# A change to a kernel

A Trainium2 kernel in raw Bass. Each change is traced through the code before it is run; then its result is given, and at the end why.

## The inputs

From the reference program:

~~~python
kernel_name = 'mk_adaln_ffn_d2_seqx_r4_a27a66'
~~~

The reference program's inputs, by name, type and shape:

~~~text
x: float32 [32, 64, 1024]
cond_128: float32 [32, 128]
fside_S_0: float32 [64]
L0_cond_weight: float32 [64, 16, 9]
L0_cond_c_weight: float32 [64, 128]
L0_ffn_w_up_codes: int32 [2818048]
L0_ffn_w_up_absmax: float32 [44032]
L0_ffn_b_up: float32 [2752]
L0_ffn_w_up_lora_a: float32 [1024, 16]
L0_ffn_w_up_lora_b: float32 [16, 2752]
L0_ffn_w_down_codes: int32 [2818048]
L0_ffn_w_down_absmax: float32 [44032]
L0_ffn_b_down: float32 [1024]
L0_ffn_w_down_lora_a: float32 [2752, 16]
L0_ffn_w_down_lora_b: float32 [16, 1024]
L1_cond_W0: float32 [128, 128]
L1_cond_b0: float32 [128]
L1_cond_W1: float32 [128, 128]
L1_cond_b1: float32 [128]
L1_cond_W2: float32 [128, 8]
L1_cond_b2: float32 [8]
L1_cond_weight: float32 [8, 64, 64, 1]
L1_cond_bias_k: float32 [8, 64]
L1_ffn_gate_w: float32 [8, 1024]
L1_ffn_gate_b: float32 [8]
L1_ffn_expert_w: float32 [8, 1024, 1024]
L1_ffn_expert_b: float32 [8, 1024]
~~~

## The kernel

This version passes the check below. Parts that the changes do not touch are left out, as marked.

~~~python
from contextlib import ExitStack
import concourse.bass as bass
import numpy as np
from concourse import mybir
F32 = mybir.dt.float32
F32R = mybir.dt.float32r
BF16 = mybir.dt.bfloat16
I32 = mybir.dt.int32
U32 = mybir.dt.uint32
ALU = mybir.AluOpType
ACT = mybir.ActivationFunctionType
AX = mybir.AxisListType
P = 128
B, CH, L = 32, 64, 1024
GROUPS, TAPS = 4, 9
GC = CH // GROUPS
J = P // GC
MB = L // J + 1
N = B * CH
HID = 2752
NT = -(-HID // P)
UNITS = NT // 2
# ... lines 23 to 27 left out
KT = L // P
R = 16
RS = 32
RK = 3 * RS
E = 8
TILES = N // P
CT = TILES // NC
LATE = 24
FIRST = 21
GQ = 32
ST = P
TABLES = 8
# ... lines 40 to 46 stand in the diff
                0.24611230194568634, 0.33791524171829224, 0.44070982933044434, 0.5626170039176941,
                0.7229568362236023, 1.0], np.float32)
def nf4_terms():
    f, terms = NF4.astype(np.float64), []
# ... lines 51 to 61 left out
def wait(eng, sem, value):
    if isinstance(value, int) and value <= 0:
        return
    eng.wait_ge(sem, value)
def rounds(eng, n, last=False):
    yield 0
    with eng.Fori(1, n - last) as i:
        yield i
    if last:
        yield n - 1
def program(nc, x_nat, x_conv, toep, cond_t, ctx_w_t, chan_bias, codes_up, codes_dn, am_up, am_dn, bias_up,
# ... lines 73 to 76 left out
    ctx = ExitStack()
    with ctx:
        def sem(name):
            return ctx.enter_context(nc.semaphore(name))
        def sb(stack, name, shape, dt=F32):
            return stack.enter_context(nc.sbuf_tensor(name, shape, dt))
        bd_dram = nc.dram_tensor("batch_kernels", (B, CH, CH), F32, kind="Internal").ap()
        x1_dram = nc.dram_tensor("x1_parts", (NC, KT, P, 2 * CHUNK), F32, kind="Internal").ap()
        z_dram = nc.dram_tensor("z_rows", (N, L), F32, kind="Internal").ap()
        x_dram = nc.dram_tensor("x_rows", (N, L), F32, kind="Internal").ap()
        ident = sb(ctx, "ident", [P, P])
        ones = sb(ctx, "ones", [P, P])
# ... lines 89 to 95 stand in the diff
        stage1 = sb(conv, "stage1", [P, KT, 2, CHUNK], F32R)
        stage2 = sb(conv, "stage2", [P, KT, 2, CHUNK], F32R)
        conv.close()
        acc = sb(late, "acc", [P, TILES, L])
# ... lines 100 to 129 left out
        hl = sb(late, "hl", [P, 4, CHUNK], F32R)
        dyn = ExitStack()
        z32 = sb(dyn, "z32", [P, 2, L])
        bdg = sb(dyn, "bdg", [P, TILES, P])
# ... lines 134 to 139 stand in the diff
        sb(tail, "gts_too", [P, KT, GQ])
        cta = sb(tail, "cta", [P, P])
        w0s = sb(tail, "w0s", [P, P])
        w1s = sb(tail, "w1s", [P, P])
# ... lines 144 to 146 left out
        b2s = sb(tail, "b2s", [1, E])
        kernb = sb(tail, "kernb", [E, P])
# ... lines 149 to 163 left out
        moe = ExitStack()
# ... lines 165 to 174 left out
        before = sb(moe, "before", [P, E, E])
# ... lines 176 to 179 left out
        oh = sb(moe, "oh", [P, TILES, E], BF16)
        ohs = sb(moe, "ohs", [P, E])
        tri_b = sb(moe, "tri_b", [P, P], BF16)
        ones_b = sb(moe, "ones_b", [P, P], BF16)
        iota_b = sb(moe, "iota_b", [P, P], BF16)
        more = sb(moe, "more", [P, E, TILES])
# ... lines 186 to 190 left out
        sloti = sb(moe, "sloti", [P, 3, TILES], I32)
        slotp = sb(moe, "slotp", [P, 2, TILES])
        atrow = sb(moe, "atrow", [P, TILES, P], BF16)
        attile = sb(moe, "attile", [P, TILES, SC], BF16)
        atcol = sb(moe, "atcol", [P, TILES, 2, SC], BF16)
        empty = sb(moe, "empty", [P, SC])
        upper = sb(moe, "upper", [P, SC])
        table = sb(moe, "table", [P, SC], I32)
        past = sb(moe, "past", [P, NSP, E])
        etf = sb(moe, "etf", [P, NSP])
        eti = sb(moe, "eti", [P, NSP], I32)
        side = sb(moe, "side", [P, NSP], I32)
        sidef = sb(moe, "sidef", [P, NSP])
        loaded = sb(moe, "loaded", [P, 2, NSP])
        loads = sb(moe, "loads", [P, 2, NSP], I32)
        through = sb(moe, "through", [P, E], I32)
        zidx = sb(moe, "zidx", [P, 4], I32)
        xidx = sb(moe, "xidx", [P, 4], I32)
        xg = sb(moe, "xg", [P, 4, L])
        zg = sb(moe, "zg", [P, 4, L])
        moe.close()
        pair = [ctx.enter_context(nc.psum_tensor(f"pair{i}", [P, 1024], F32)) for i in range(4)]
        bank = [pair[i // 2][:, i % 2 * 512:(i % 2 + 1) * 512] for i in range(8)]
        ident_ready, ones_ready = sem("ident_ready"), sem("ones_ready")
        mlp_const, kerns_in, ffn_const = sem("mlp_const"), sem("kerns_in"), sem("ffn_const")
        mlp_mm, mlp_act, mlp_dve, att_ready = sem("mlp_mm"), sem("mlp_act"), sem("mlp_dve"), sem("att_ready")
        agg_mm, agg_ready, aggs_stored, bdg_zero = sem("agg_mm"), sem("agg_ready"), sem("aggs_stored"), sem("bdg_zero")
        aggb_mm, aggb_ready = sem("aggb_mm"), sem("aggb_ready")
        ctx_const, ctx_mm, ctx_split, mask_ready, ctxd_ready, tz_in = (sem(n) for n in (
            "ctx_const", "ctx_mm", "ctx_split", "mask_ready", "ctxd_ready", "tz_in"))
        xcv_in = [sem(f"xcv_in{i}") for i in range(4)]
        conv_mm, x1h_ready, x1l_ready = sem("conv_mm"), sem("x1h_ready"), sem("x1l_ready")
        x1_stored = [sem(f"x1_stored{i}") for i in range(NC)]
        acc_in = [sem(f"acc_in{i}") for i in range(NC)]
        codes_in = [sem(f"codes_in{i}") for i in range(2)]
        lora_in, lora_split, lora_high_ready, lora_ready = (sem(n) for n in (
            "lora_in", "lora_split", "lora_high_ready", "lora_ready"))
        am_in = sem("am_in")
        head_ready, term_ready, term_added, scaled, ab_mm, w_ready, wh_ready, wl_ready = (sem(n) for n in (
            "head_ready", "term_ready", "term_added", "scaled", "ab_mm", "w_ready", "wh_ready", "wl_ready"))
        x1_in = [sem(f"x1_in{i}") for i in range(KT)]
        x1_used = sem("x1_used")
        up_mm, relu_done, hh_ready, hl_ready = sem("up_mm"), sem("relu_done"), sem("hh_ready"), sem("hl_ready")
        dn_mm, acc_added = sem("dn_mm"), sem("acc_added")
        bdg_in = sem("bdg_in")
# ... lines 236 to 241 stand in the diff
        iotas, route_const, route_dve, route_mm, row_ready, slot_mm, table_ready, tiles_ready = (sem(n) for n in (
            "iotas", "route_const", "route_dve", "route_mm", "row_ready", "slot_mm", "table_ready", "tiles_ready"))
        zidx_ready, xidx_ready = sem("zidx_ready"), sem("xidx_ready")
        zg_in = [sem(f"zg_in{i}") for i in range(4)]
        xg_in = [sem(f"xg_in{i}") for i in range(4)]
        xb_in = [sem(f"xb_in{i}") for i in range(4)]
        wraw_in = [[sem(f"wraw_in{b}{i}") for i in range(KT)] for b in range(2)]
        whr_ready, wlr_ready, chunk_mm = sem("whr_ready"), sem("wlr_ready"), sem("chunk_mm")
        tr_mm, zth_ready, ztl_ready, y_ready = sem("tr_mm"), sem("zth_ready"), sem("ztl_ready"), sem("y_ready")
        out_done = [sem(f"out_done{i}") for i in range(4)]
        act_passed, pool_passed, dve_passed = sem("act_passed"), sem("pool_passed"), sem("dve_passed")
# ... lines 253 to 261 left out
        def _(sp):
            for dst, src in ((ct[:], cond_t), (cwt[:], ctx_w_t), (cbias[:], chan_bias)):
                sp.dma_start(dst, src).then_inc(ctx_const, 16)
            sp.dma_start(tz0[:], toep).then_inc(tz_in, 16)
            def load_pair(p):
                wait(sp, conv_mm, 2 * p - 6)
# ... lines 268 to 321 left out
            sp.wait_ge(up_mm, 1)
            sp.wait_ge(x1_stored[0], 16 * KT)
            sp.dma_start(tz1[:], toep).then_inc(tz_in, 16)
# ... lines 325 to 328 left out
            for i in rounds(sp, UNITS // 2, last=True):
                for k in range(8):
                    if not isinstance(i, int) or i == 0 or k < 7:
                        load_codes(i, k + 5)
                    load_scales(i, k + 4)
                    if not isinstance(i, int) or i == 0 or k < 7:
                        load_lora(i, k + 5)
                    if not isinstance(i, int) or i > 0 or k + 2 >= NC:
                        load_x1(i, k + 2)
# ... lines 338 to 344 stand in the diff
            sp.dma_start(kerns[:], kern).then_inc(kerns_in, 16)
            load_x1(UNITS // 2, 2)
            load_x1(UNITS // 2, 3)
            def store_rows(c):
                for t in range(CT * c, CT * (c + 1)):
                    sp.wait_ge(acc_added, TILES * (UNITS - 1) + t + 1)
                    sp.dma_start(x_dram[t * P:(t + 1) * P], acc[:, t]).then_inc(x_stored[t % 2], 16)
            sp.dma_start(pick[:], gate_pick).then_inc(gts_in, 16)
            sp.wait_ge(bdg_zero, 1)
            sp.dma_start(gts[:], gate_t).then_inc(gts_in, 16)
            store_rows(0)
            store_rows(1)
            store_rows(2)
            store_rows(3)
            def load_expert(e):
                for kt in range(KT):
# ... lines 361 to 372 stand in the diff
                sp.wait_ge(wlr_ready, done)
                load_expert(e)
        @block.gpsimd
        def _(pool):
            last_row = pool.to_reg(N - 1)
            nc.gpsimd.memset(ident[:], 0.0).then_inc(ident_ready, 1)
            nc.gpsimd.memset(ones[:], 1.0).then_inc(ones_ready, 1)
# ... lines 380 to 398 left out
            for kt in range(KT):
                wait(pool, dn_mm, kt // 2)
                store_x1(3, kt)
            with pool.Fori(1, UNITS // 2) as i:
                for c in range(NC):
                    pool.wait_ge(acc_added, i * 32 + 4 * (c + 1))
                    pool.dma_start(acc[:, bass.ds(i + (CT * c - 1), 1)].rearrange("p a l -> p (a l)"),
                                   x_nat[bass.ds(i * P + (CT * c - 1) * P, P)], accum_op=ALU.add).then_inc(acc_in[c], 16)
            pool.wait_ge(term_ready, NCH * WT)
            nc.gpsimd.memset(bdg[:], 0.0).then_inc(bdg_zero, 1)
            pool.wait_ge(agg_ready, 2)
# ... lines 410 to 414 left out
            for c in range(2):
                pool.dma_start(bdg[c * CH:(c + 1) * CH, :, c * CH:(c + 1) * CH], bd_dram.rearrange(
                    "(t c) i o -> c i t o", c=2)[c]).then_inc(bdg_in, 16)
            pool.wait_ge(acc_added, TILES * UNITS)
            nc.gpsimd.iota(iota_i[:], [[1, P]], base=0, channel_multiplier=0).then_inc(iotas, 1)
            nc.gpsimd.iota(lane_i[:], [[1, 1]], base=1, channel_multiplier=1).then_inc(iotas, 1)
            nc.gpsimd.memset(tri[:], 1.0).then_inc(iotas, 1)
# ... lines 422 to 434 stand in the diff
                pool.sem_inc(pool_passed, 1)
                rows = zidx[:, s % 4:s % 4 + 1]
                if isinstance(i, int) and 4 * i + s < 3:
                    rows = table[:, s:s + 1]
                    pool.sem_inc(zidx_ready, 1)
                else:
                    nc.gpsimd.tensor_copy(rows, table[:, bass.ds(i * 4 + s, 1)]).then_inc(zidx_ready, 1)
                    wait(pool, zidx_ready, i * 4 + s + 1)
                    pool.sem_inc(pool_passed, 1)
                pool.indirect_dma_start(zg[:, s % 4], None, z_dram, bass.IndirectOffsetOnAxis(rows, 0),
                                        bounds_check=last_row, oob_is_err=False).then_inc(zg_in[s % 4], 16)
            def gather_x(i, s):
                wait(pool, out_done[s % 4], i * 16 + 16 * (s // 4))
                pool.sem_inc(pool_passed, 1)
                nc.gpsimd.tensor_copy(xidx[:, s % 4:s % 4 + 1], table[:, bass.ds(i * 4 + s, 1)]).then_inc(xidx_ready, 1)
                wait(pool, xidx_ready, i * 4 + s + 1)
                pool.sem_inc(pool_passed, 1)
                pool.indirect_dma_start(xg[:, s % 4], None, x_dram, bass.IndirectOffsetOnAxis(xidx[:, s % 4:s % 4 + 1], 0),
                                        bounds_check=last_row, oob_is_err=False).then_inc(xg_in[s % 4], 16)
            def add_bias(i, s):
                e = pool.value_load(eti[0:1, bass.ds(i * 4 + s, 1)], min_val=0, max_val=E - 1)
                wait(pool, xg_in[s % 4], i * 16 + 16 * (s // 4 + 1))
                pool.sem_inc(pool_passed, 1)
                pool.dma_start(xg[:, s % 4], exp_b[bass.ds(e, 1)].broadcast_to([P, L]), accum_op=ALU.add
                               ).then_inc(xb_in[s % 4], 16)
            def scatter(i, s):
                wait(pool, y_ready, i * 4 + s + 1)
                pool.sem_inc(pool_passed, 1)
                pool.indirect_dma_start(out, bass.IndirectOffsetOnAxis(xidx[:, s % 4:s % 4 + 1], 0), xg[:, s % 4], None,
                                        bounds_check=last_row, oob_is_err=False).then_inc(out_done[s % 4], 16)
            def tile(i, s):
                left = NS if not isinstance(i, int) else NS - 4 * i - s
                if left > 3:
                    gather_z(i, s + 3)
                if left > 2:
                    gather_x(i, s + 2)
# ... lines 471 to 479 stand in the diff
            for i in rounds(pool, NS // 4):
                for s in range(4):
                    tile(i, s)
            for s in range(NS % 4):
# ... lines 484 to 487 left out
        def _(act):
# ... lines 489 to 491 left out
            nc.scalar.activation(ctxp[:], bank[3][:, 0:CH], ACT.Copy).then_inc(ctx_split, 1)
            def perceptron(step):
                if step == 0:
                    act.wait_ge(mlp_mm, 1)
                    nc.scalar.activation(hid1[:], bank[2][:, 0:B], ACT.Gelu, bias=b0s[:, 0:1]).then_inc(mlp_act, 1)
                elif step == 1:
                    act.wait_ge(mlp_mm, 2)
                    nc.scalar.activation(hid2[:], bank[3][:, 0:B], ACT.Gelu, bias=b1s[:, 0:1]).then_inc(mlp_act, 1)
# ... lines 500 to 531 left out
            def relu(i, q):
                act.wait_ge(up_mm, i * 8 + q + 1)
                act.sem_inc(act_passed, 1)
                for s in range(2):
                    nc.scalar.activation(bank[s], bank[s], ACT.Relu,
                                         bias=bup[:, bass.ds(i * 4 + 2 * (q // 4) + s, 1)]).then_inc(relu_done, 1)
# ... lines 538 to 606 left out
            high(UNITS // 2, 3)
            relu(UNITS // 2, 1)
            perceptron(0)
            perceptron(1)
            relu(UNITS // 2, 2)
            perceptron(2)
            relu(UNITS // 2, 3)
# ... lines 614 to 630 stand in the diff
                nc.scalar.activation(zth[:, s % 2], pair[2 + s % 2][:].rearrange("p (k s) -> p k s", k=KT),
                                     ACT.Copy).then_inc(zth_ready, 1)
            def convert_high(i, s):
                load = [act.value_load(loads[0:1, b, bass.ds(i * 4 + s, 1)], min_val=16, max_val=8 * E + 16) for b in range(2)]
                buf = act.value_load(side[0:1, bass.ds(i * 4 + s, 1)], min_val=0, max_val=1)
                for kt in range(KT):
                    for b in range(2):
                        act.wait_ge(wraw_in[b][kt], load[b])
                    wait(act, chunk_mm, i * 32 + KT * (s - 1) + kt + 1)
                    nc.scalar.activation(whr[:, kt], wraw[:, bass.ds(buf, 1), kt].rearrange("p a n -> p (a n)"),
                                         ACT.Copy).then_inc(whr_ready, 1)
                    if kt == (1 if isinstance(i, int) and i == s == 0 else 2):
                        z_high(i, s)
            for k in range(2):
                act.wait_ge(x_stored[k], 16 * TILES // 2)
# ... lines 646 to 652 left out
        def _(dve):
            def perceptron(step):
# ... lines 655 to 669 left out
                else:
                    dve.wait_ge(aggb_mm, 1)
                    for c in range(2):
                        rows = slice(64 * c, 64 * c + 64)
# ... lines 674 to 842 left out
            for k in range(NC):
                for row in range(TILES)[(slice(0, CT), slice(CT, 3 * CT), slice(3 * CT, TILES), slice(0, 0))[k]]:
                    dve.wait_ge(acc_added, TILES * (UNITS - 2) + row + 1)
                    nc.vector.tensor_tensor(acc[:, row], acc[:, row], bdn[:], ALU.add).then_inc(bias_added, 1)
# ... lines 847 to 853 left out
                elif k == 2:
                    perceptron(3)
                for j in range(CT):
                    add_down(UNITS // 2, k, j)
            def by_tile(row):
# ... lines 859 to 887 stand in the diff
                    dve.wait_ge(route_const, 2)
                    nc.vector.tensor_scalar(rising[:], iota_f[:, 0:E], -1.0, float(E), ALU.mult, ALU.add).then_inc(route_const, 1)
                    nc.vector.tensor_scalar(room[:], iota_f[:, 0:TILES], float(ST), None, ALU.mult).then_inc(route_const, 1)
                    nc.vector.tensor_tensor(before[:], by_entry(iota_f[:, 0:E], E),
                                            iota_f[:, 0:E].rearrange("p (o e) -> p o e", o=1).broadcast_to([P, E, E]),
                                            ALU.is_gt).then_inc(route_const, 1)
                    nc.vector.tensor_copy(tri_b[:], tri[:]).then_inc(route_const, 1)
# ... lines 895 to 901 stand in the diff
                ins.then_inc(route_dve, 1)
# ... lines 903 to 908 stand in the diff
            link(nc.vector.reduce_max(peak[:], top[:], AX.X))
            link(nc.vector.tensor_tensor(own, top[:], by_entry(peak[:], E), ALU.is_equal))
# ... lines 911 to 924 stand in the diff
            link(nc.vector.tensor_copy(sloti[:, 0], slotf[:]))
            nc.vector.tensor_single_scalar(sloti[:, 1], sloti[:, 0], P - 1, ALU.bitwise_and)
            link(nc.vector.tensor_single_scalar(sloti[:, 2], sloti[:, 0], P.bit_length() - 1, ALU.arith_shift_right))
            link(nc.vector.tensor_copy(slotp[:], sloti[:, 1:3]))
            link(nc.vector.tensor_tensor(attile[:], by_entry(slotp[:, 1], SC),
                                         iota_f[:, 0:SC].rearrange("p (o c) -> p o c", o=1).broadcast_to([P, TILES, SC]),
                                         ALU.is_equal))
            nc.vector.tensor_scalar(atcol[:, :, 0], attile[:], lane[:, 0:1], None, ALU.mult).then_inc(digits_ready, 1)
            nc.vector.tensor_tensor(atcol[:, :, 1], attile[:], by_entry(iota_f[:, 0:TILES], SC), ALU.mult).then_inc(digits_ready, 1)
            for t in range(TILES):
                nc.vector.tensor_scalar(atrow[:, t], iota_b[:], slotp[:, 0, t:t + 1], None, ALU.is_equal).then_inc(row_ready, 1)
            link(nc.vector.tensor_tensor(past[:, :, 0:E - 1],
                                         start[:, 1:E].rearrange("p (o e) -> p o e", o=1).broadcast_to([P, NSP, E - 1]),
# ... lines 938 to 947 stand in the diff
            dve.wait_ge(tiles_ready, 2)
            nc.vector.tensor_single_scalar(side[:], eti[:], 1, ALU.bitwise_and).then_inc(tiles_ready, 1)
            dve.wait_ge(tiles_ready, 3)
# ... lines 951 to 953 left out
            nc.vector.tensor_tensor(loaded[:, 1], etf[:], sidef[:], ALU.add).then_inc(tiles_ready, 1)
            dve.wait_ge(tiles_ready, 6)
            for b in range(2):
                nc.vector.tensor_scalar(loads[:, b], loaded[:, b], 8.0, 16.0, ALU.mult, ALU.add).then_inc(tiles_ready, 1)
            def z_low(i, s):
                dve.wait_ge(zth_ready, i * 4 + s + 1)
                nc.vector.tensor_tensor(ztl[:, s % 2], pair[2 + s % 2][:].rearrange("p (k s) -> p k s", k=KT), zth[:, s % 2],
                                        ALU.subtract).then_inc(ztl_ready, 1)
            def add_rows(i, s):
                wait(dve, chunk_mm, i * 32 + KT * (s + 1))
                dve.wait_ge(xb_in[s % 4], i * 16 + 16 * (s // 4 + 1))
                nc.vector.tensor_tensor(xg[:, s % 4], xg[:, s % 4], pair[s % 2][:], ALU.add).then_inc(y_ready, 1)
            def convert_low(i, s):
# ... lines 967 to 972 stand in the diff
                        z_low(i, s)
                if not (isinstance(i, int) and i == s == 0):
                    add_rows(*before_it(i, s))
            def before_it(i, s):
                return (i, s - 1) if s else (i - 1, 3)
            dve.sem_inc(wlr_ready, 1)
# ... lines 979 to 986 left out
        def _(pe):
            mm = nc.tensor.matmul
# ... lines 989 to 996 left out
            mm(bank[3][:, 0:CH], ones[0:1, :], cbias[:], start=False, stop=True).then_inc(ctx_mm, 1)
# ... lines 998 to 1015 left out
            def aggregate(g):
                pe.wait_ge(aggb_ready, 2)
                pe.wait_ge(kerns_in, 16)
                for c in range(4):
                    j = 4 * g + c
                    ins = mm(bank[2 + g][c * B:(c + 1) * B], att_t[:], kerns[:, j * 512:(j + 1) * 512], start=True, stop=True)
                ins.then_inc(agg_mm, 1)
            def conv(k):
# ... lines 1024 to 1034 left out
                for g in range(GROUPS):
                    for d in range(2):
                        ins = mm(whole_bank[:, :, g * GC:(g + 1) * GC], xcv[h][p % 4][:, k % 2, g, d:d + P], tz[h][:, d, g],
                                 start=False, stop=g == GROUPS - 1 and d == 1)
                ins.then_inc(conv_mm, 1)
            def lora_pair(i, n, h):
# ... lines 1041 to 1043 left out
                for c in range(4):
                    ins = mm(pair[1][:, c * 2 * P:(c + 1) * 2 * P], lora[:, (4 * h + c) * P:(4 * h + c + 1) * P],
                             lora_t[:].rearrange("p s n -> p (s n)"), start=True, stop=True)
                ins.then_inc(ab_mm, 1)
            def lora_product(i, n):
# ... lines 1049 to 1054 left out
                for h in range(2):
                    if n % 4 < 2:
                        for c in range(4):
                            ins = mm(bank[2 + h][:, c * P:(c + 1) * P], lora[:, (4 * h + c) * P:(4 * h + c + 1) * P],
                                     lora_t[:, n % 2], start=True, stop=True)
                    else:
                        ins = mm(bank[2 + h], lora_t[:, n % 2], lora[:, h * 512:(h + 1) * 512], start=True, stop=True)
                ins.then_inc(ab_mm, 1)
            def up(i, q, between=None, halves=None):
                pe.wait_ge(wl_ready, i * 8 + 4 * (q // 4) + 2)
                wait(pe, hl_ready, i * 8 + q)
                for kt in range(KT):
# ... lines 1067 to 1073 left out
                    for s in range(2):
                        c = slice(kt * P, (kt + 1) * P)
                        n = 4 * (q // 4) + s
                        ins = three(bank[s], high_part(n)[:, c], low_part(n)[:, c], parts[:, kt, 0], parts[:, kt, 1],
# ... lines 1078 to 1085 left out
            def down(i, q, between=None):
# ... lines 1087 to 1089 left out
                for j in range(CT):
                    wait(pe, acc_added, i * 32 + 4 * q + j - 1)
                    c = slice(j * P, (j + 1) * P)
                    for dh in range(2):
                        d = slice(dh * 512, (dh + 1) * 512)
                        for s in range(2):
                            n = 4 * (q // 4) + 2 + s
                            ins = three(bank[4 + 2 * (j % 2) + dh], hh[:, 2 * hp + s, c], hl[:, 2 * hp + s, c],
# ... lines 1098 to 1101 left out
            def last_whole(sums, c, hp, last):
                for dh in range(2):
                    d = slice(dh * 512, (dh + 1) * 512)
                    ins = three(sums[dh], hh[:, 2 * hp, c], hl[:, 2 * hp, c], high_part(2)[:, d], low_part(2)[:, d],
                                not last, last)
                return ins
            def last_halves(sums, c, hp, last):
                for k, (a, b) in enumerate(((hh, high_part(3)), (hh, low_part(3)), (hl, high_part(3)))):
                    for dh in range(2):
                        rows, d = slice(dh * 64, (dh + 1) * 64), slice(dh * 512, (dh + 1) * 512)
                        ins = mm(sums[dh], a[rows, 2 * hp + 1, c], b[rows, d], start=k == 0 and not last, stop=k == 2 and last)
                return ins
            def last_down(q):
# ... lines 1115 to 1117 left out
                for j in range(CT):
# ... lines 1119 to 1121 left out
                    for k in (j % 2, 1 - j % 2):
                        ins = last_halves(sums, c, hp, k != j % 2) if k else last_whole(sums, c, hp, k != j % 2)
# ... lines 1124 to 1146 left out
            for k in range(NC):
                if k < NC - 1:
                    up(UNITS // 2, k + 1).then_inc(up_mm, 1)
                    perceptron(2 * k)
# ... lines 1151 to 1223 stand in the diff
                for kt in range(KT):
                    ins = nc.tensor.transpose(pair[2 + s % 2][:, kt * P:(kt + 1) * P], zg[:, s % 4, kt * P:(kt + 1) * P], ident[:])
                ins.then_inc(tr_mm, 1)
            def product(i, s):
                pe.wait_ge(ztl_ready, i * 4 + s + 1)
                wait(pe, y_ready, i * 4 + s - 1)
                for kt in range(KT):
                    pe.wait_ge(wlr_ready, i * 32 + KT * s + kt + 2)
                    for h in range(2):
                        d = slice(h * 512, (h + 1) * 512)
                        ins = three(bank[2 * (s % 2) + h], zth[:, s % 2, kt], ztl[:, s % 2, kt], whr[:, kt, d],
                                    wlr[:, kt, d], kt == 0, kt == KT - 1)
                    ins.then_inc(chunk_mm, 1)
                    if kt == 1 and not (isinstance(i, int) and 4 * i + s == NS - 1):
# ... lines 1238 to 1243 stand in the diff
            for s in range(NS % 4):
                product(NS // 4, s)
def layouts(x, cond_128, fside_S_0, L0_cond_weight, L0_cond_c_weight, L0_ffn_w_up_codes, L0_ffn_w_up_absmax,
            L0_ffn_b_up, L0_ffn_w_up_lora_a, L0_ffn_w_up_lora_b, L0_ffn_w_down_codes, L0_ffn_w_down_absmax, L0_ffn_b_down,
            L0_ffn_w_down_lora_a, L0_ffn_w_down_lora_b, L1_cond_W0, L1_cond_b0, L1_cond_W1, L1_cond_b1, L1_cond_W2,
            L1_cond_b2, L1_cond_weight, L1_cond_bias_k, L1_ffn_gate_w, L1_ffn_gate_b, L1_ffn_expert_w, L1_ffn_expert_b):
    def padded(a, axis, size):
        room = [(0, 0)] * a.ndim
        room[axis] = (0, size - a.shape[axis])
        return np.pad(a, room)
# ... lines 1254 to 1277 left out
    return dict(
        x_nat=x.reshape(N, L), x_conv=x_conv, toep=toep.reshape(P, 2, GROUPS, P), cond_t=np.tile(cond_128.T, (1, P // B)),
        ctx_w_t=L0_cond_c_weight.T, chan_bias=fside_S_0.reshape(1, CH), codes_up=cu.reshape(NT, P, L), codes_dn=cd,
        am_up=au, am_dn=ad, bias_up=bias_up.T,
        lora_tab=np.concatenate([L0_ffn_w_up_lora_a.reshape(P, J, R).transpose(2, 1, 0).reshape(R, L),
                                 L0_ffn_w_down_lora_b] * 3),
        lora_up_b=np.concatenate([lora_b, nothing] * 3, 1), lora_dn_at=np.concatenate([nothing, lora_a] * 3, 1),
        bias_dn=L0_ffn_b_down.reshape(1, L), w0=L1_cond_W0, b0=L1_cond_b0.reshape(P, 1), w1=L1_cond_W1,
# ... lines 1286 to 1292 stand in the diff
    from concourse.bass_utils import run_bass_kernel_spmd
    arrays = {name: np.ascontiguousarray(a) for name, a in layouts(**{k: np.asarray(a) for k, a in inputs.items()}).items()}
    nc = bacc.Bacc("TRN2", target_bir_lowering=False, num_devices=1)
    args = {name: nc.dram_tensor(name, a.shape, mybir.dt.from_np(a.dtype), kind="ExternalInput").ap()
# ... lines 1297 to 1301 left out
~~~

## The check

Each version is built for the chip and then run in the instruction-level simulator with its race detector on. The run must end, and the outputs must be finite and agree with the reference within bounds. A version can fail by a data race, a semaphore race, a deadlock, NaN or inf, wrong values, a read of memory that it has not written, or a refusal by the build. The simulator fills memory that was never written with NaN and refuses most reads of bytes that still belong to an earlier tile.

## Change 1, to the kernel above

~~~diff
--- before.py
+++ after.py
@@ -40,7 +40,7 @@
 NS = (N + E * (ST - 1)) // ST
 NSP = NS + 1
 SC = NS * ST // P
-ONEHOT = 5
+ONEHOT = 6
 EMPTY = 1 << 20
 NF4 = np.array([-1.0, -0.6961928009986877, -0.5250730514526367, -0.39491748809814453, -0.28444138169288635,
                 -0.18477343022823334, -0.09105003625154495, 0.0, 0.07958029955625534, 0.16093020141124725,
@@ -89,7 +89,7 @@
         att_t = sb(ctx, "att_t", [E, B])
         logits = sb(ctx, "logits", [P, TILES, E])
         aggb = sb(ctx, "aggb", [P, TILES])
-        gbs = sb(ctx, "gbs", [P, 1])
+        gbs = sb(ctx, "gbs", [P, E])
         pick = sb(ctx, "pick", [P, E])
         late = ExitStack()
         conv = ExitStack()
@@ -134,6 +134,8 @@
         gts = sb(dyn, "gts", [P, KT, GQ])
         zt = sb(dyn, "zt", [P, L])
         lt = sb(dyn, "lt", [P, 2, P])
+        rowsum = sb(dyn, "rowsum", [P, 2, E])
+        shift = sb(dyn, "shift", [P, TILES, E])
         dyn.close()
         term = sb(late, "term", [P, 2, L])
         codes = sb(late, "codes", [P, 2, L], I32)
@@ -236,6 +238,8 @@
         bdn_in, bias_added = sem("bdn_in"), sem("bias_added")
         z_mm, z_ready, z_tr, zt_ready, gate_mm, lt_ready, pick_mm, logit_ready = (sem(n) for n in (
             "z_mm", "z_ready", "z_tr", "zt_ready", "gate_mm", "lt_ready", "pick_mm", "logit_ready"))
+        gsum_mm, shift_ready, rowsum_ready, mix_mm = (sem(n) for n in (
+            "gsum_mm", "shift_ready", "rowsum_ready", "mix_mm"))
         gts_in, digits_ready = sem("gts_in"), sem("digits_ready")
         z_stored = [sem(f"z_stored{i}") for i in range(2)]
         x_stored = [sem(f"x_stored{i}") for i in range(2)]
@@ -338,7 +342,7 @@
             sp.wait_ge(scaled, WT)
             sp.wait_ge(ab_mm, WT)
             for dst, src in ((cta[:], cond_t), (w0s[:], w0), (b0s[:], b0), (w1s[:], w1), (b1s[:], b1), (w2s[:], w2),
-                             (b2s[:], b2), (kernb[:], kern_b), (gbs[:], gate_b)):
+                             (b2s[:], b2), (kernb[:], kern_b), (gbs[:], gate_b.broadcast_to([P, E]))):
                 sp.dma_start(dst, src).then_inc(mlp_const, 16)
             sp.dma_start(bdn[:], bias_dn.broadcast_to([P, L])).then_inc(bdn_in, 16)
             sp.wait_ge(dn_mm, TILES * (UNITS - 1))
@@ -361,12 +365,15 @@
                     if e > 1:
                         sp.wait_ge(wraw_in[e % 2][kt], 16 * (e // 2 + e % 2))
                     else:
-                        sp.wait_ge(z_ready, KT * e + kt + 1)
+                        sp.wait_ge(zt_ready, KT * e + kt + 1)
                     sp.dma_start(wraw[:, e % 2, kt], exp_w[e, :, kt]).then_inc(wraw_in[e % 2][kt], 16)
             for kt in range(KT):
                 sp.sem_inc(wraw_in[1][kt], 16)
             load_expert(0)
             load_expert(1)
+            for t in range(TILES):
+                sp.wait_ge(z_ready, t + 1)
+                sp.dma_start(z_dram[t * P:(t + 1) * P], z32[:, t % 2]).then_inc(z_stored[t % 2], 16)
             sp.wait_ge(tiles_ready, TABLES)
             for e in range(2, E):
                 done = sp.value_load(through[0:1, e - 1:e], min_val=1, max_val=NS * KT + 1)
@@ -422,13 +429,6 @@
             pool.wait_ge(iotas, 3)
             nc.gpsimd.affine_select(out=tri[:], in_=tri[:], compare_op=ALU.is_gt, fill=0.0, base=0,
                                     pattern=[[1, P]], channel_multiplier=-1).then_inc(iotas, 1)
-            for i in rounds(pool, TILES // 2):
-                for k in range(2):
-                    wait(pool, z_ready, i * 2 + k + 1)
-                    pool.dma_start(z_dram[bass.ds(i * 2 * P + k * P, P)], z32[:, k]).then_inc(z_stored[k], 16)
-            for k in range(2):
-                pool.wait_ge(z_stored[k], 16 * TILES // 2)
-                pool.wait_ge(x_stored[k], 16 * TILES // 2)
             pool.wait_ge(table_ready, 1)
             def gather_z(i, s):
                 wait(pool, tr_mm, i * 4 + s - 3)
@@ -471,9 +471,14 @@
                 if left > 1:
                     add_bias(i, s + 1)
                 scatter(i, s)
-            for s in range(3):
+            for k in range(2):
+                pool.wait_ge(z_stored[k], 16 * TILES // 2)
+            gather_z(0, 0)
+            for k in range(2):
+                pool.wait_ge(x_stored[k], 16 * TILES // 2)
+            gather_x(0, 0)
+            for s in range(1, 3):
                 gather_z(0, s)
-            gather_x(0, 0)
             gather_x(0, 1)
             pool.wait_ge(tiles_ready, TABLES)
             add_bias(0, 0)
@@ -614,17 +619,34 @@
             for g in range(2):
                 aggregated(g)
             act.wait_ge(aggb_ready, 2)
-            def z_bias(i, p):
-                act.wait_ge(z_mm, i * 2 + p + 1)
-                wait(act, z_stored[p % 2], i * 16 + 16 * (p // 2))
-                wait(act, z_tr, i * 2 + p - 1)
-                nc.scalar.activation(z32[:, p % 2], pair[2 * (p % 2)][:], ACT.Identity,
-                                     bias=aggb[:, bass.ds(i * 2 + p, 1)]).then_inc(z_ready, 1)
-            z_bias(0, 0)
-            z_bias(0, 1)
-            for i in rounds(act, TILES // 2 - 1):
-                for k in range(2):
-                    z_bias(i, k + 2)
+            def z_bias(t):
+                act.wait_ge(z_mm, t + 1)
+                wait(act, z_stored[t % 2], 16 * (t // 2))
+                nc.scalar.activation(z32[:, t % 2], pair[t % 2][:], ACT.Identity, bias=aggb[:, t:t + 1]).then_inc(z_ready, 1)
+            def gate_row(t):
+                act.wait_ge(gate_mm, t + 1)
+                wait(act, pick_mm, t - 1)
+                nc.scalar.activation(lt[:, t % 2], bank[6 + t % 2][:, 0:P], ACT.Copy).then_inc(lt_ready, 1)
+            def row_sum(t):
+                act.wait_ge(pick_mm, t + 1)
+                wait(act, mix_mm, t - 1)
+                nc.scalar.activation(rowsum[:, t % 2], bank[4 + t % 2][:, 0:E], ACT.Copy).then_inc(rowsum_ready, 1)
+            def logit(t):
+                act.wait_ge(mix_mm, t + 1)
+                nc.scalar.activation(logits[:, t], bank[4 + t % 2][:, E:2 * E], ACT.Copy).then_inc(logit_ready, 1)
+            for t in range(TILES + 2):
+                if t < TILES:
+                    gate_row(t)
+                if 0 <= t - 1 < TILES:
+                    row_sum(t - 1)
+                if t == TILES:
+                    z_bias(0)
+                elif t == TILES + 1:
+                    z_bias(1)
+                if t > 1:
+                    logit(t - 2)
+            for t in range(2, TILES):
+                z_bias(t)
             def z_high(i, s):
                 act.wait_ge(tr_mm, i * 4 + s + 1)
                 wait(act, chunk_mm, i * 32 + KT * (s - 1))
@@ -859,29 +881,19 @@
                 return row.rearrange("p (o e) -> p o e", o=1).broadcast_to([P, TILES, E])
             def by_entry(column, entries):
                 return column.rearrange("p (t o) -> p t o", o=1).broadcast_to([P, column.shape[1], entries])
-            def z_copied(i, k):
-                dve.wait_ge(z_tr, i * 2 + k + 1)
-                wait(dve, gate_mm, i * 2 + k)
-                nc.vector.tensor_copy(zt[:], pair[1][:]).then_inc(zt_ready, 1)
-            def logit(i, k):
-                dve.wait_ge(gate_mm, i * 2 + k + 1)
-                dve.sem_inc(dve_passed, 1)
-                wait(dve, pick_mm, i * 2 + k - 1)
-                nc.vector.tensor_scalar(lt[:, k], bank[6 + k][:, 0:P], gbs[:, 0:1], None, ALU.add).then_inc(lt_ready, 1)
-            def picked(i, k):
-                dve.wait_ge(pick_mm, i * 2 + k + 1)
-                dve.sem_inc(dve_passed, 1)
-                nc.vector.tensor_copy(logits[:, bass.ds(i * 2 + k, 1)].rearrange("p t e -> p (t e)"),
-                                      bank[6 + k][:, P:P + E]).then_inc(logit_ready, 1)
-            for i in rounds(dve, TILES // 2):
-                for k in range(2):
-                    z_copied(i, k)
-                    logit(i, k)
-                    if k:
-                        picked(i, 0)
-                    elif not isinstance(i, int):
-                        picked(i - 1, 1)
-                if isinstance(i, int):
+            def row_copied(t):
+                dve.wait_ge(z_tr, t + 1)
+                wait(dve, gate_mm, t)
+                nc.vector.tensor_copy(zt[:], pair[t % 2][:]).then_inc(zt_ready, 1)
+            for t in range(TILES):
+                row_copied(t)
+                if t == 0:
+                    dve.wait_ge(gsum_mm, 1)
+                    nc.vector.tensor_tensor(shift[:], by_entry(aggb[:], E), by_tile(bank[5][:, 0:E]), ALU.mult).then_inc(shift_ready, 1)
+                    dve.wait_ge(shift_ready, 1)
+                    nc.vector.tensor_tensor(shift[:], shift[:], by_tile(gbs[:]), ALU.add).then_inc(shift_ready, 1)
+                    dve.wait_ge(shift_ready, 2)
+                elif t == 1:
                     dve.wait_ge(iotas, 4)
                     nc.vector.tensor_copy(lane[:], lane_i[:]).then_inc(route_const, 1)
                     nc.vector.tensor_copy(iota_f[:], iota_i[:]).then_inc(route_const, 1)
@@ -895,7 +907,6 @@
                     nc.vector.tensor_copy(ones_b[:], ones[:]).then_inc(route_const, 1)
                     nc.vector.tensor_copy(iota_b[:], iota_f[:]).then_inc(route_const, 1)
                     dve.wait_ge(route_const, 8)
-            picked(TILES // 2 - 1, 1)
             step = [0]
             def link(ins):
                 step[0] += 1
@@ -903,6 +914,7 @@
                 dve.wait_ge(route_dve, step[0])
             dve.wait_ge(logit_ready, TILES)
             own = oh[:]
+            link(nc.vector.tensor_tensor(logits[:], logits[:], shift[:], ALU.add))
             link(nc.vector.reduce_max(peak[:], logits[:], AX.X))
             link(nc.vector.tensor_tensor(top[:], logits[:], by_entry(peak[:], E), ALU.is_equal))
             link(nc.vector.tensor_tensor(top[:], top[:], by_tile(rising[:]), ALU.mult))
@@ -911,14 +923,14 @@
             link(nc.vector.reduce_sum(ohs[:], own.rearrange("p t e -> p e t"), AX.X))
             dve.wait_ge(route_mm, 1)
             dve.wait_ge(route_mm, 2)
-            link(nc.vector.tensor_tensor(more[:], by_entry(bank[2][:, 0:E], TILES),
+            link(nc.vector.tensor_tensor(more[:], by_entry(bank[4][:, 0:E], TILES),
                                          room[:].rearrange("p (o e) -> p o e", o=1).broadcast_to([P, E, TILES]), ALU.is_gt))
             link(nc.vector.reduce_sum(ntl[:], more[:], AX.X))
             link(nc.vector.tensor_tensor(earlier[:], before[:], ntl[:].rearrange("p (o e) -> p o e", o=1).broadcast_to([P, E, E]),
                                          ALU.mult))
             link(nc.vector.reduce_sum(start[:], earlier[:], AX.X))
             link(nc.vector.scalar_tensor_tensor(out=place[:], in0=by_tile(start[:]), scalar=float(ST),
-                                                in1=bank[0][:, 0:P].rearrange("p (t e) -> p t e", e=E),
+                                                in1=bank[6][:, 0:P].rearrange("p (t e) -> p t e", e=E),
                                                 op0=ALU.mult, op1=ALU.add))
             link(nc.vector.tensor_tensor(place[:], place[:], own, ALU.mult))
             link(nc.vector.reduce_sum(slotf[:], place[:], AX.X))
@@ -938,10 +950,10 @@
                                          by_entry(iota_f[:, 0:NSP], E - 1), ALU.is_le))
             link(nc.vector.reduce_sum(etf[:], past[:, :, 0:E - 1], AX.X))
             dve.wait_ge(slot_mm, 1)
-            link(nc.vector.tensor_scalar(empty[:], bank[3][:, 0:SC], 0.0, float(EMPTY), ALU.is_equal, ALU.mult))
-            link(nc.vector.scalar_tensor_tensor(out=upper[:], in0=bank[3][:, SC:2 * SC], scalar=float(P), in1=empty[:],
+            link(nc.vector.tensor_scalar(empty[:], bank[5][:, 0:SC], 0.0, float(EMPTY), ALU.is_equal, ALU.mult))
+            link(nc.vector.scalar_tensor_tensor(out=upper[:], in0=bank[5][:, SC:2 * SC], scalar=float(P), in1=empty[:],
                                                 op0=ALU.mult, op1=ALU.add))
-            nc.vector.scalar_tensor_tensor(out=table[:], in0=bank[3][:, 0:SC], scalar=-1.0, in1=upper[:], op0=ALU.add,
+            nc.vector.scalar_tensor_tensor(out=table[:], in0=bank[5][:, 0:SC], scalar=-1.0, in1=upper[:], op0=ALU.add,
                                            op1=ALU.add).then_inc(table_ready, 1)
             nc.vector.tensor_scalar(through[:], start[:], float(KT), 1.0, ALU.mult, ALU.add).then_inc(tiles_ready, 1)
             nc.vector.tensor_copy(eti[:], etf[:]).then_inc(tiles_ready, 1)
@@ -967,6 +979,8 @@
                 buf = dve.value_load(side[0:1, bass.ds(i * 4 + s, 1)], min_val=0, max_val=1)
                 for kt in range(KT):
                     dve.wait_ge(whr_ready, i * 32 + KT * s + kt + 1)
+                    if isinstance(i, int) and i == s == 0:
+                        dve.wait_ge(z_mm, KT + kt + 1)
                     nc.vector.tensor_tensor(wlr[:, kt], wraw[:, bass.ds(buf, 1), kt].rearrange("p a n -> p (a n)"),
                                             whr[:, kt], ALU.subtract).then_inc(wlr_ready, 1)
                     if kt == (1 if isinstance(i, int) and i == s == 0 else 2):
@@ -1151,73 +1165,83 @@
                 last_down(k)
                 if k < 2:
                     perceptron(2 * k + 1)
-            def z_product(i, p):
-                wait(pe, z_ready, i * 2 + p - 1)
+            def z_product(t):
+                wait(pe, z_ready, t - 1)
                 for h in range(2):
-                    rows = acc[:, i * 2 + p, h * 512:(h + 1) * 512]
-                    ins = mm(bank[4 * (p % 2) + h], bdg[:, i * 2 + p], rows,
-                             start=True, stop=True)
+                    ins = mm(bank[2 * (t % 2) + h], bdg[:, t], acc[:, t, h * 512:(h + 1) * 512], start=True, stop=True)
                 ins.then_inc(z_mm, 1)
-            def z_transposed(i, p):
-                pe.wait_ge(z_ready, i * 2 + p + 1)
-                wait(pe, zt_ready, i * 2 + p)
+            def x1_transposed(t):
+                pe.wait_ge(acc_added, TILES * (UNITS - 1) + t + 1)
+                wait(pe, zt_ready, t - 1)
                 for kt in range(KT):
-                    ins = nc.tensor.transpose(pair[1][:, kt * P:(kt + 1) * P], z32[:, p % 2, kt * P:(kt + 1) * P], ident[:])
+                    ins = nc.tensor.transpose(pair[t % 2][:, kt * P:(kt + 1) * P], acc[:, t, kt * P:(kt + 1) * P], ident[:])
                 ins.then_inc(z_tr, 1)
-            def gate(i, p):
-                pe.wait_ge(zt_ready, i * 2 + p + 1)
-                wait(pe, lt_ready, i * 2 + p - 1)
+            def gate(t):
+                pe.wait_ge(zt_ready, t + 1)
+                wait(pe, lt_ready, t - 1)
                 for kt in range(KT):
-                    ins = mm(bank[6 + p][kt % 4 * GQ:(kt % 4 + 1) * GQ, 0:P], gts[:, kt], zt[:, kt * P:(kt + 1) * P],
+                    ins = mm(bank[6 + t % 2][kt % 4 * GQ:(kt % 4 + 1) * GQ, 0:P], gts[:, kt], zt[:, kt * P:(kt + 1) * P],
                              start=kt < 4, stop=kt >= 4)
                 ins.then_inc(gate_mm, 1)
-            def pick_out(i, k):
-                pe.wait_ge(lt_ready, i * 2 + k + 1)
-                wait(pe, logit_ready, i * 2 + k - 1)
-                mm(bank[6 + k][:, P:P + E], lt[:, k], pick[:], start=True, stop=True).then_inc(pick_mm, 1)
-            pe.wait_ge(gts_in, 32)
-            pe.wait_ge(bdg_in, 32)
-            pe.wait_ge(acc_added, TILES * (UNITS - 1) + 1)
-            z_product(0, 0)
-            pe.wait_ge(acc_added, TILES * UNITS)
-            z_product(0, 1)
-            for i in range(TILES // 2):
-                for k in range(2):
-                    z_transposed(i, k)
-                    if i < TILES // 2 - 1:
-                        z_product(i, k + 2)
-                    gate(i, k)
-                    if k:
-                        pick_out(i, 0)
-                    elif i > 0:
-                        pick_out(i - 1, 1)
-            pick_out(TILES // 2 - 1, 1)
+            def pick_out(t):
+                pe.wait_ge(lt_ready, t + 1)
+                wait(pe, logit_ready, t - 1)
+                mm(bank[4 + t % 2][:, 0:E], lt[:, t % 2], pick[:], start=True, stop=True).then_inc(pick_mm, 1)
+            def mix(t):
+                pe.wait_ge(rowsum_ready, t + 1)
+                mm(bank[4 + t % 2][:, E:2 * E], bdg[:, t], rowsum[:, t % 2], start=True, stop=True).then_inc(mix_mm, 1)
+            pe.wait_ge(agg_ready, 2)
+            pe.wait_ge(aggb_ready, 2)
+            for t in range(TILES + 3):
+                if t < TILES:
+                    x1_transposed(t)
+                if t == 0:
+                    pe.wait_ge(gts_in, 32)
+                    pe.wait_ge(acc_added, TILES * UNITS)
+                    for kt in range(KT):
+                        ins = mm(bank[5][:, 0:E], ones[:], gts[:, kt, 0:E], start=kt == 0, stop=kt == KT - 1)
+                    ins.then_inc(gsum_mm, 1)
+                if 0 <= t - 1 < TILES:
+                    gate(t - 1)
+                if t == 3:
+                    pe.wait_ge(shift_ready, 2)
+                    pe.wait_ge(bdg_in, 32)
+                if 0 <= t - 2 < TILES:
+                    pick_out(t - 2)
+                if t == TILES:
+                    pe.wait_ge(zt_ready, TILES - 1)
+                    z_product(0)
+                elif t == TILES + 1:
+                    z_product(1)
+                if t > 2:
+                    mix(t - 3)
+            for t in range(2, 4):
+                z_product(t)
+            pe.wait_ge(route_dve, ONEHOT)
+            pe.wait_ge(route_const, 8)
+            mm(bank[6][:, 0:P], tri_b[:], oh[:].rearrange("p t e -> p (t e)"), start=True, stop=False)
+            for j in range(1, TILES):
+                ins = mm(bank[6][:, j * E:P], ones_b[:], oh[:, 0:TILES - j].rearrange("p t e -> p (t e)"),
+                         start=False, stop=j == TILES - 1)
+            ins.then_inc(route_mm, 1)
+            pe.wait_ge(route_dve, ONEHOT + 1)
+            mm(bank[4][:, 0:E], ones[:], ohs[:], start=True, stop=True).then_inc(route_mm, 1)
+            for t in range(4, 9):
+                z_product(t)
+            pe.wait_ge(digits_ready, 2)
+            for t in range(TILES):
+                pe.wait_ge(row_ready, t + 1)
+                ins = mm(bank[5][:, 0:2 * SC], atrow[:, t], atcol[:, t].rearrange("p d c -> p (d c)"), start=t == 0,
+                         stop=t == TILES - 1)
+            ins.then_inc(slot_mm, 1)
+            for t in range(9, TILES):
+                z_product(t)
+            pe.wait_ge(z_ready, TILES - 1)
             def spin(ps, count, blocks=CT):
                 for _ in range(count):
                     mm(ps[:, 0:blocks * P].rearrange("p (c n) -> p c n", n=P), ones[:].bitcast(F32R),
                        ones[:].bitcast(F32R).rearrange("p (o n) -> p o n", o=1).broadcast_to([P, blocks, P]),
                        start=True, stop=True)
-            spin(bank[4], 5)
-            pe.wait_ge(route_dve, ONEHOT)
-            pe.wait_ge(route_const, 8)
-            mm(bank[0][:, 0:P], tri_b[:], oh[:].rearrange("p t e -> p (t e)"), start=True, stop=False)
-            for j in range(1, TILES):
-                ins = mm(bank[0][:, j * E:P], ones_b[:], oh[:, 0:TILES - j].rearrange("p t e -> p (t e)"),
-                         start=False, stop=j == TILES - 1)
-            ins.then_inc(route_mm, 1)
-            pe.wait_ge(route_dve, ONEHOT + 1)
-            mm(bank[2][:, 0:E], ones[:], ohs[:], start=True, stop=True).then_inc(route_mm, 1)
-            spin(bank[7], 25)
-            pe.wait_ge(digits_ready, 2)
-            for t in range(TILES):
-                pe.wait_ge(row_ready, t + 1)
-                ins = mm(bank[3][:, 0:2 * SC], atrow[:, t], atcol[:, t].rearrange("p d c -> p (d c)"), start=t == 0,
-                         stop=t == TILES - 1)
-                if t < TILES - 1:
-                    spin(bank[7], 1, 1)
-            ins.then_inc(slot_mm, 1)
-            spin(bank[7], 24)
-            pe.wait_ge(table_ready, 1)
             def rows_transposed(i, s):
                 pe.wait_ge(zg_in[s % 4], i * 16 + 16 * (s // 4 + 1))
                 wait(pe, ztl_ready, i * 4 + s - 1)
@@ -1238,6 +1262,7 @@
                         rows_transposed(i, s + 1)
             rows_transposed(0, 0)
             spin(bank[7], 7)
+            pe.wait_ge(z_ready, TILES)
             for i in rounds(pe, NS // 4):
                 for s in range(4):
                     product(i, s)
@@ -1286,7 +1311,7 @@
         b1=L1_cond_b1.reshape(P, 1), w2=L1_cond_W2, b2=L1_cond_b2.reshape(1, E),
         kern=kern.transpose(0, 2, 1).reshape(E, CH * CH), kern_b=np.concatenate([L1_cond_bias_k] * 2, 1),
         gate_t=padded(L1_ffn_gate_w.T.reshape(KT, P, E).transpose(1, 0, 2), 2, GQ),
-        gate_b=padded(L1_ffn_gate_b, 0, P).reshape(P, 1), gate_pick=np.tile(np.eye(GQ, E, dtype=np.float32), (P // GQ, 1)),
+        gate_b=L1_ffn_gate_b.reshape(1, E), gate_pick=np.tile(np.eye(GQ, E, dtype=np.float32), (P // GQ, 1)),
         exp_w=L1_ffn_expert_w.transpose(0, 2, 1).reshape(E, KT, P, L).transpose(0, 2, 1, 3), exp_b=L1_ffn_expert_b)
 def kernel(**inputs):
     import concourse.bacc as bacc
~~~

### Trace

1. Hunks in order:
   - ONEHOT goes 5 to 6.
   - gbs becomes [P, E].
   - rowsum (64 B per partition) and shift (512 B) are appended to the `dyn` stack.
   - Four semaphores are added: gsum_mm, shift_ready, rowsum_ready, mix_mm.
   - gbs is loaded by broadcast from gate_b, now (1, E).
   - SP: wraw loads wait on zt_ready instead of z_ready, and SP takes over the z_dram stores.
   - Pool: its z stores go, and the first gathers are reordered around z_stored and x_stored.
   - ACT: z_bias moves to pair0/pair1; gate_row, row_sum and logit are new.
   - DVE: row_copied, the shift computation, a logits add, route banks 0/2/3 become 6/4/5, and a z_mm wait is added in convert_low.
   - PE: x1_transposed, gsum, gate, pick_out and mix are pipelined; z products are spread through routing; most spins go.
   - Host: gate_b layout.

2. Sizes: N = 2048, TILES = 16, KT = 8, NC = CT = 4, NS = 3064 // 128 = 23. Pair0 is banks 0,1, pair1 is 2,3, pair2 is 4,5, pair3 is 6,7.

3. Algebra. Old logits were W(bdgᵀx + aggb) + b. New: transpose x, gate gives Wx, pick_out folds the four quadrant groups and turns it to rows, mix applies `bdg[:, t]` as lhsT, the same operand as z_product. The lost term is aggb times the sum of W: gsum multiplies ones by `gts[:, kt, 0:E]` over eight kt, giving that column sum on all partitions. `shift` = aggb × bank5 + gbs, shape [P,16,8]. The new gbs broadcasts each entry over partitions, as bias_dn is broadcast. The result is the same up to fp32 rounding; only a near-tie in the maximum could differ.

4. ONEHOT. Links before the one-hot: add, reduce_max, is_equal, mult, reduce_max, is_equal into own. That is six, so `route_dve >= ONEHOT` covers oh, and link seven is ohs, matching ONEHOT + 1.

5. Does x1_transposed collide with the FFN's banks? t=0 writes pair0 after `acc_added >= TILES*(UNITS-1)+1`, the condition under which the old z_product(0,0) wrote banks 0,1. Pair1 at t=1 comes after the full `acc_added >= TILES*UNITS` at t=0 and after `agg_ready >= 2`, which covers ACT's reads of banks 2,3. Bank 5 (gsum) and banks 4, 6, 7 also follow the full count. Later, x1_transposed(2) waits zt_ready 1, so pair0 has been copied.

6. zt is a single buffer: row_copied(t) waits gate_mm t, so gate(t-1) has read it. gate(t) on bank 6+t%2 waits lt_ready t-1, so gate_row(t-2) is done with that bank. lt[t%2] waits pick_mm t-1 and rowsum[t%2] waits mix_mm t-1; both are the consumers two trips earlier.

7. Banks 4,5: pick_out(t) writes columns 0:8 after logit_ready t-1, i.e. logit(t-2) has read. mix(t) writes 8:16 only after rowsum_ready t+1, so ACT is not reading the bank. gsum's bank 5 is first rewritten by pick_out(1) at PE t=3, behind `shift_ready >= 2`. start=True clears bits of finished single matmuls only. No conflict here.

8. Deadlock: PE trip t needs ACT at most through trip t-2 (logit(t-4), row_sum(t-3)); ACT trip t needs PE trip t+1. Middle, t=8: pick_out(6) needs lt_ready 7 and logit_ready 5; gate_row(6) needs gate_mm 7 from PE trip 7, logit(4) needs mix(4), also PE trip 7. End: ACT trip 16 row_sum(15) needs pick_out(15) at PE 17, which needs logit(13) from ACT 15; mix(15) at PE 18 needs rowsum_ready 16. z_bias(0) needs only z_product(0) at PE 16. The chain drains.

9. z products: z_product(0) overwrites pair0 after zt_ready 15 (row_copied(14)). z_product(1) overwrites pair1 after gate(15), which waited zt_ready 16. From t=2 z_ready t-1 protects the pair. z_bias(t) waits z_stored[t%2] at 16·(t//2); SP stores t after z_ready t+1, so only one store per semaphore is in flight. SP reaches the stores after zt_ready 16, independent of z_bias, so z_bias(2) cannot hang.

10. Routing banks: bank 6's last reader gate_row(14) and banks 4,5's last readers logit(14), logit(15) precede logit_ready 16, which DVE waits for before the links that PE waits on. The removed `table_ready` wait on PE: rows_transposed(0,0) rewrites banks 4,5 after zg_in, and Pool issues that gather only after table_ready and z_stored. DVE's last bank 5 read is therefore ordered. product(0,·) rewrites banks 0-3 after `z_ready >= TILES`.

11. DVE's new aggb read has no direct wait. PE waits `aggb_ready >= 2` before any gsum, and DVE waits gsum_mm, so the same-engine read-after-write is fenced by a semaphore; the Trainium skill's VectorE page says such a fence is needed. The gbs load still shares mlp_const; the waiters' counts are left out, but the number of DMAs is unchanged. Each shift operation has at most one PSUM input.

12. acc now stays live through routing. Which moe tiles lie over it is left out. The added `z_mm >= KT + kt + 1` before wlr[kt] suggests wlr lies over rows 8-15. The first whr writes follow z_bias(15) on ACT, which waited z_mm 16, and ACT also waits x_stored.

13. `dyn` overlays. z32 8192, bdg 8192, gts 1024, zt 4096, lt 1024 make 22528 B; rowsum and shift end at 23104. The same bytes hold term, codes, gts_too (exactly under gts), then cta, w0s and other tail tiles. Those perceptron and kernel operands are read before agg_ready and aggb_ready. Could the aggregate source of the bd_dram store lie under zt or shift? Formerly bdg_in preceded every transpose; now it is waited only at t=3. The placement of that buffer is in left-out lines, so this stays a possibility, not a finding.

14. Pool: gather_z(0,0) writes zg before x_stored is waited; x_stored guards acc and x_dram, and gather_x(0,0) still waits it. z_dram rows are complete by z_stored 128 on each semaphore.

15. Weighing: no printed line gives a fault. The riskiest new access is zt and the shift bytes written while earlier tail tiles drain; `pe.wait_ge(agg_ready, 2)` and `aggb_ready` close it for the engines, while the store DMA is unseen. A data race there is the leading alternative; a pass is forecast.

Verdict before the run: it passes the check (chance of passing: 76 in 100).

### Result

The version passed the check.

## Why change 1 passed

A near version failed with a data race:

~~~text
RaceCondition: Single-core race (core 0)
WRITE(zg) without proper synchronization with prior op WRITE(z32) which is Activation instruction #670, but this WRITE is only synchronized with Activation instructions through #668. The current op is SDMA packets on SWDGE queue 0 (qPoolDynamic) engines 0,1,2,3,4,5,6,7,8,9,10,11,12,13,14,15 (#54 on engine 0).
Prior Instruction I-2773 : ACT Activation wait:S[z_stored0]>=64 out=[dt.float32@z32_set:[[2048, 128], [1, 1024]]] in=[dt.float32@pair0_set:[[1024, 128], [1, 1024]], dt.float32@aggb_set+8:[[16, 128], [1, 1]], 1, 0] func=ActivationFunctionType.Identity  update:S[z_ready]++1
[cut]
~~~

From that version to this one (the hunks that bear on the fault; 4 others are left out):

~~~diff
--- before.py
+++ after.py
@@ -475,15 +472,10 @@
                     add_bias(i, s + 1)
                 scatter(i, s)
-            pool.wait_ge(upto_ready, 2)
-            stores = [pool.value_load(upto[0:1, k:k + 1], min_val=16, max_val=16 * TILES) for k in range(2)]
             for k in range(2):
-                pool.wait_ge(z_stored[k], stores[k])
-                pool.sem_inc(pool_passed, 1)
+                pool.wait_ge(z_stored[k], 16 * TILES // 2)
             gather_z(0, 0)
             for k in range(2):
                 pool.wait_ge(x_stored[k], 16 * TILES // 2)
             gather_x(0, 0)
-            for k in range(2):
-                pool.wait_ge(z_stored[k], 16 * (TILES // 2 + k))
             for s in range(1, 3):
                 gather_z(0, s)
@@ -954,12 +946,4 @@
             for t in range(TILES):
                 nc.vector.tensor_scalar(atrow[:, t], iota_b[:], slotp[:, 0, t:t + 1], None, ALU.is_equal).then_inc(row_ready, 1)
-            link(nc.vector.tensor_scalar(reach[:, TILES:TILES + 1], bank[4][0:1, 0:1], 1.0, float(ST), ALU.max, ALU.min))
-            link(nc.vector.tensor_scalar(reach[:, 0:TILES], bank[6][0:1, 0:P].rearrange("p (t e) -> p t e", e=E)[:, :, 0],
-                                         reach[:, TILES:TILES + 1], None, ALU.is_lt))
-            link(nc.vector.reduce_sum(reach[:, TILES + 1:TILES + 2], reach[:, 0:TILES], AX.X))
-            link(nc.vector.tensor_scalar(reach[:, TILES + 2:TILES + 3], reach[:, TILES + 1:TILES + 2], float(TILES - 1), 8.0,
-                                         ALU.min, ALU.mult))
-            nc.vector.tensor_scalar(upto[:, 0:1], reach[:, TILES + 2:TILES + 3], 8.0, None, ALU.add).then_inc(upto_ready, 1)
-            nc.vector.tensor_scalar(upto[:, 1:2], reach[:, TILES + 1:TILES + 2], 8.0, 16.0, ALU.mult, ALU.add).then_inc(upto_ready, 1)
             link(nc.vector.tensor_tensor(past[:, :, 0:E - 1],
                                          start[:, 1:E].rearrange("p (o e) -> p o e", o=1).broadcast_to([P, NSP, E - 1]),
~~~

The place most likely to break is the first gather: zg comes from the `moe` stack, and the message shows that its bytes overlap z32, which ACT's `z_bias` is still filling while routing runs.

Pool now holds `pool.wait_ge(z_stored[k], 16 * TILES // 2)` for both k ahead of `gather_z(0, 0)`: 128 on each semaphore, so all sixteen stores. SP issues store t only after `sp.wait_ge(z_ready, t + 1)`, so every `z_bias` write has finished too. This protects both the z_dram rows and the z32 bytes.

The near version waited for `stores[k]`, a count read from `upto`. That may be enough for the z_dram rows the first gather needs, but not for the memory it overwrites. Its message names the pair: WRITE(zg) by the SWDGE queue against WRITE(z32) by Activation #670, the instruction that waits `z_stored0>=64`. Since 64 is 16·(t // 2), that is likely `z_bias(8)`. Being synchronized through #668, likely `z_bias(6)`, fits a gather released before `z_bias(8)` was known complete. The full counts in that version stood only after `gather_z(0, 0)`, so this is likely the gather that raced.

The rule, that a write must be ordered after the earlier writer of the same bytes, comes from the message. Nothing here was run on a chip.

The trace in hindsight. Steps 9 and 14 decided the pass: step 9 ties each store to its `z_bias`, and step 14 puts the gather behind 128 on each z_stored. Step 14 gave that wait only the z_dram reason and missed that zg overlies z32, the risk the near run shows. Step 15 chose zt and shift as riskiest instead.

Step 7 is false in "single matmuls only": gsum is a group of eight matmuls in bank 5, and `pick_out(1)` clears its bits as well. It is finished and read by then, so the conclusion stands.

Steps 12 and 13 rested on left-out lines and inferred placement. For this simulator run, the pass settles step 13's doubt about the bd_dram store's source and step 15's race.

To carry over. When a gather is moved earlier or its wait is cut to the rows it reads, check also which live tile its destination overlies, and that the wait covers that tile's last write and read.
